# A change to a kernel

A Trainium2 kernel in raw Bass. Each change is traced through the code before it is run; then its result is given, and at the end why.

## The inputs

From the reference program:

~~~python
kernel_name = 'mk_gnn_preln_d2_gnn_r8_42a9e3'
~~~

The reference program's inputs, by name, type and shape:

~~~text
x: float32 [6250, 128]
src: int32 [106250]
dst: int32 [106250]
edge_attr_64: float32 [106250, 64]
edge_weight: float32 [106250]
L0_gnn_W: float32 [128, 128]
L0_gnn_b_lin: float32 [128]
L0_gnn_alpha: float32 [1, 4, 64]
L0_gnn_bias: float32 [128]
L1_gnn_We1: float32 [64, 128]
L1_gnn_be1: float32 [128]
L1_gnn_We2: float32 [128, 128]
L1_gnn_be2: float32 [128]
L1_gnn_Wt: float32 [1, 128]
L1_gnn_bt: float32 [128]
L1_gnn_Wn1: float32 [256, 128]
L1_gnn_bn1: float32 [128]
L1_gnn_Wn2: float32 [128, 128]
L1_gnn_bn2: float32 [128]
~~~

## The kernel

This version passes the check below. Parts that the changes do not touch are left out, as marked.

~~~python
from contextlib import ExitStack
import concourse.bass as bass
from concourse import mybir
from concourse.alu_op_type import AluOpType as ALU
P = 128
N = 6250
E = 106250
CH = 128
EC = 64
HEADS = 4
HC = CH // HEADS
# ... lines 12 to 19 stand in the diff
UB = 4
UNITS = -(-NB // UB)
EARLY = 3
TG = 4
GE = TG * P
RG = 8
HALF = RG // 2
GROUPS = -(-E // (GE * RG)) * RG
TILES = GROUPS * TG
ROUNDS = GROUPS // RG
EPAD = TILES * P
RT = RG * TG
ACCW = (N + P + P - 1) // P * P
# ... lines 33 to 38 left out
RING = 3 * RG
SPAN_SIZES = [HALF] + [RG] * (ROUNDS - 1) + [HALF]
SPANS = [(sum(SPAN_SIZES[:r]), z) for r, z in enumerate(SPAN_SIZES)]
TURNS = len(SPANS)
RAW_TURNS = 2
RAW = sum(SPAN_SIZES[:RAW_TURNS]) * TG
WORK = UNITS_A + RAW // UA
ZERO_PARTS = 5
LINE_TILES = [g * TG for g in range(28, GROUPS, 14)]
LINE_STEP = 15
LINE_TILES1 = [g * TG for g in range(LINE_STEP + 7, GROUPS, LINE_STEP)]
RAW1 = 8
RG1 = 12
# ... lines 52 to 58 stand in the diff
    ACT = mybir.ActivationFunctionType
    AX = mybir.AxisListType
    ds = bass.ds
    ctx = ExitStack()
    with ctx:
        ctx.enter_context(nc.allow_non_contiguous_dma(reason="columns of 128 numbers"))
        def sb(name, shape, dt=fp32, st=ctx):
            return st.enter_context(nc.sbuf_tensor(name, shape, dt))
        def sem(name):
            return ctx.enter_context(nc.semaphore(name))
        pair = [ctx.enter_context(nc.psum_tensor(f"pair{n}", [P, 2, 512], fp32)) for n in range(2)]
        upper = [ctx.enter_context(nc.psum_tensor(f"bank{n}", [P, 512], fp32)) for n in range(4, 8)]
        bank = [pair[n // 2][:, n % 2, :] for n in range(4)] + [b[:, :] for b in upper]
# ... lines 72 to 74 left out
        x_rows = sb("x_rows", [P, NB, CH])
# ... lines 76 to 78 left out
        acc = acc2[:, 0, :]
# ... lines 80 to 88 left out
        index = sb("index", [P, TILES], i32)
# ... lines 90 to 92 left out
        wn2 = sb("wn2", [P, CH])
        first_in, idx_in, dst_in, rel_done = (sem(n) for n in ("first_in", "idx_in", "dst_in", "rel_done"))
        with ExitStack() as st:
# ... lines 96 to 168 left out
            def converted(r):
                last = (SPANS[r][0] + SPANS[r][1]) * TG
                return UNITS_A + -(-last // UA)
            bias_in, biased, dn_used, set_done, sc = (
                sem(n) for n in ("bias_in", "biased", "dn_used", "set_done", "sc"))
            dn_in = [sem(f"dn_in{q}") for q in range(2)]
            (pen_ready, pen_turned, lg_kept, lg_turned, seg_ready, ends_turned, rows_ready, carry_turned, delta_ready, spread, shift_ready,
             top_ready, w_ready, w_turned, ew_ready, factor_done) = (
                sem(n) for n in ("pen_ready", "pen_turned", "lg_kept", "lg_turned", "seg_ready", "ends_turned", "rows_ready", "carry_turned",
                                 "delta_ready", "spread", "shift_ready", "top_ready", "w_ready", "w_turned", "ew_ready", "factor_done"))
            oh0, scaled0, agg0, acc0 = (sem(n) for n in ("oh0", "scaled0", "agg0", "acc0"))
            half_in = [sem(f"half_in{s}") for s in range(RING // HALF)]
            line_in = [sem(f"line_in{s}") for s in range(LINE_SLOTS)]
            line_index_in = sem("line_index_in")
# ... lines 183 to 185 left out
                return tiles(r) + 2
            def lines(r):
                return SH * pitch(r) - 2
# ... lines 189 to 195 stand in the diff
            def row_of(n):
                if n in LINE_TILES:
                    return rows_x[:, LINE_TILES.index(n) % LINE_SLOTS, :]
                return rows0[:, n % (RING * TG), :]
            def ring_parts(r):
                n, end = SPANS[r][0] * TG, (SPANS[r][0] + SPANS[r][1]) * TG
                cuts = sorted({n, end, *(x for x in range(n, end) if x % (RING * TG) == 0), *(x + d for x in LINE_TILES for d in (0, 1) if n <= x < end)})
                return list(zip(cuts, cuts[1:]))
# ... lines 204 to 208 left out
            def turned_cols(base, r):
                return bank[6][0:1, base:base + 2 * SH * pitch(r)].rearrange("o (w h n) -> o w h n", w=2, h=SH)[:, :, :, 0:tiles(r)]
            with nc.Block() as block:
                @block.sync
                def _(sp):
                    def load_x(c):
                        u0, u1 = X_PARTS[c]
                        b0, b1 = u0 * UA, min(u1 * UA, NB)
                        sp.dma_start(x_rows[:, b0:b1, :], a["x"][b0 * P:b1 * P, :].rearrange("(b p) c -> p b c", p=P)).then_inc(x_in[c], 16)
                    def halo(r):
                        at = sum(SH * pitch(q) for q in range(r))
                        sp.dma_start(dn[0:lines(r), r % 2, :], a["dst_halo"][at:at + lines(r), :]).then_inc(dn_in[r % 2], 16)
                    regs = [sp.alloc_register(f"line{q}") for q in range(BATCH)]
                    def line(j):
                        if j >= LINE_SLOTS:
                            sp.wait_ge(agg0, LINE_TILES[j - LINE_SLOTS] // TG + 1)
                        for o in range(0, P, BATCH):
                            sp.load(regs, line_index[0:1, j * P + o:j * P + o + BATCH])
                            for q, v in enumerate(regs):
                                row = sp.snap(v, min_val=0, max_val=N - 1)
                                sp.dma_start(rows_x[o + q:o + q + 1, j % LINE_SLOTS, :], table1[ds(row, 1), :]).then_inc(line_in[j % LINE_SLOTS], 16)
                    sp.dma_start(index[:, 0:RAW], a["src_tile"][:, 0:RAW]).then_inc(raw_idx_in, 16)
                    for c in range(len(X_PARTS)):
                        load_x(c)
                    sp.dma_start(index[:, RAW:], a["src_tile"][:, RAW:]).then_inc(idx_in, 16)
                    sp.dma_start(dst_first[:, :], a["dst_first"]).then_inc(first_in, 16)
                    sp.dma_start(dst_int[:, :], a["dst_tile"]).then_inc(dst_in, 16)
                    sp.dma_start(first_all[:, :], a["dst_first"].rearrange("o t -> (o t)").partition_broadcast(P)).then_inc(dst_in, 16)
                    sp.dma_start(bias_all[:, :], a["bias"].partition_broadcast(P)).then_inc(bias_in, 16)
                    sp.dma_start(wn2[:, :], a["Wn2"]).then_inc(w2_in, 16)
                    sp.dma_start(bn2_all[:, :], a["bn2"].partition_broadcast(P)).then_inc(w2_in, 16)
                    sp.dma_start(line_index[:, :], a["src_lines"]).then_inc(line_index_in, 16)
                    halo(0)
                    halo(1)
                    for w in range(UNITS_A):
                        b0, b1 = starts(w), starts(w) + size(w)
                        sp.wait_ge(logits_in, w + 1)
                        sp.dma_start(table1[b0 * P:b1 * P, :].rearrange("(b p) c -> p b c", p=P), feat[:, b0:b1, 0:RW]).then_inc(table_out, 16)
                    sp.wait_ge(line_index_in, 16)
                    sp.wait_ge(table_out, 16 * UNITS_A)
                    for j in range(len(LINE_TILES)):
                        line(j)
                    sp.wait_ge(w2_in, 32)
                @block.gpsimd
                def _(gp):
                    gp.memset(alpha_bd[:, :], 0.0).then_inc(const_set, 1)
                    gp.iota(iota_int[:, :], pattern=[[1, P]], base=0, channel_multiplier=0).then_inc(iota_done, 1)
                    gp.iota(iota_cint[:, :], pattern=[[1, 1]], base=0, channel_multiplier=1).then_inc(iota_done, 1)
                    gp.memset(ident[:, :], 0.0).then_inc(sel_done, 1)
                    gp.wait_ge(sel_done, 1)
                    gp.affine_select(out=ident[:, :], in_=ident[:, :], compare_op=ALU.not_equal, fill=1.0, base=0,
                                     pattern=[[-1, P]], channel_multiplier=1).then_inc(sel_done, 1)
                    gp.memset(eps_col[:, :], EPS).then_inc(sel_done, 1)
                    gp.wait_ge(raw_idx_in, 16)
                    for n in range(RAW):
                        gp.indirect_dma_start(rows0[:, n, 0:CH], None, a["x"],
                                              bass.IndirectOffsetOnAxis(index[:, n:n + 1], 0)).then_inc(half_in[n // (TG * HALF)], 16)
                    gp.wait_ge(idx_in, 16)
                    gp.wait_ge(table_out, 16 * UNITS_A)
                    for g in range(RAW // TG, GROUPS):
# ... lines 269 to 275 stand in the diff
                def _(dve):
                    regs = [dve.alloc_register(f"first0_{q}") for q in range(HALF * TG)]
# ... lines 278 to 293 left out
                    def statistics(w):
# ... lines 295 to 297 left out
                        if w >= UNITS_A:
                            for s in range(starts(w) // (TG * HALF), (starts(w) + size(w) - 1) // (TG * HALF) + 1):
                                dve.wait_ge(half_in[s], 16 * TG * HALF)
# ... lines 301 to 398 left out
                    def add(n, v):
# ... lines 400 to 428 left out
                    at = first_of(0)
# ... lines 430 to 432 left out
                    for r in range(1, TURNS + 1):
                        span = groups(r - 1)
                        for k, g in enumerate(span):
                            if k and k % HALF == 0:
                                at = first_of(g)
# ... lines 438 to 446 left out
                            logits_at, ends_at, carries_at, _ = parts_after(r)
# ... lines 448 to 454 left out
                        if r < TURNS:
                            at = first_of(groups(r)[0])
# ... lines 457 to 459 left out
                def _(pe):
# ... lines 461 to 468 left out
                    def turn(w):
# ... lines 470 to 472 left out
                        for j in range(size(w)):
                            last = pe.transpose(row_sums[w % 2][:, j * P:(j + 1) * P], normed[:, w % 2, j, :], ident[:, :])
                        last.then_inc(turned, 1)
                    def project(w):
# ... lines 477 to 481 left out
                        for j in range(size(w)):
                            last = pe.matmul(product(w)[:, j, :], feats_t[:, w % 2, j * P:(j + 1) * P], w0_ext[:, 0:width(w)], start=True, stop=True)
# ... lines 484 to 489 left out
                    def turn_own(w):
# ... lines 491 to 495 left out
                        for j in range(size(w)):
                            last = pe.transpose(row_sums[w % 2][:, j * P:(j + 1) * P], feat[:, starts(w) + j, 0:CH], ident[:, :])
# ... lines 498 to 501 left out
                    def turn_penalties(r):
                        n, step = lines(r), SH * pitch(r)
                        pe.wait_ge(pen_ready, r + 1)
                        for way in range(2):
                            last = pe.transpose(bank[6][0:1, way * step:way * step + n], row_pen[0:n, way:way + 1], ident[0:n, 0:n])
# ... lines 507 to 511 left out
                    def turn_row_ends(r):
                        n, step = lines(r), SH * pitch(r)
                        pe.wait_ge(seg_ready, r + 1)
                        for way, col in enumerate((P - 1, 0)):
                            last = pe.transpose(bank[6][0:1, (2 + way) * step:(2 + way) * step + n], seg_max[0:n, col:col + 1], ident[0:n, 0:n])
                        last.then_inc(ends_turned, 1)
                    def turn_carries(r):
                        n = lines(r)
                        pe.wait_ge(rows_ready, 2 * (r + 1))
                        for way in range(2):
                            last = pe.matmul(bank[7][0:n, way:way + 1], runs[SPANS[r][1]][:, way, 2 * way:2 * way + n], ident[0:1, 0:1], start=True, stop=True)
                        last.then_inc(carry_turned, 1)
                    def spread_delta(r):
                        pe.wait_ge(delta_ready, r + 1)
                        pe.wait_ge(shift_ready, r + 1)
                        for h in range(SH):
                            pe.matmul(bank[4][:, P:P + 1], select[:, h, :], delta[:, 1, h:h + 1], start=(h == 0), stop=(h == SH - 1))
                        for h in range(SH):
                            last = pe.matmul(bank[4][:, P + 1:P + 2], select_w[:, h, :], delta[:, 1, h:h + 1], start=(h == 0), stop=(h == SH - 1))
                        last.then_inc(spread, 1)
# ... lines 532 to 537 left out
                    def sum_group(r, g):
# ... lines 539 to 541 left out
                        pe.wait_ge(oh0, (g + 1) * TG)
                        if g >= 2:
                            pe.wait_ge(acc0, (g - 1) * TG)
# ... lines 545 to 550 stand in the diff
                        last.then_inc(agg0, 1)
                    turn_penalties(0)
                    turn_logits(0)
# ... lines 554 to 560 stand in the diff
                            sum_group(r - 1, g)
                            if r == TURNS:
                                continue
# ... lines 564 to 568 left out
                            if k == ends_at:
                                turn_row_ends(r)
                            if k == carries_at:
# ... lines 572 to 578 stand in the diff
                    act.wait_ge(const_set, 1)
                    for h in range(HEADS):
                        half = (h % 2) * 64
# ... lines 582 to 590 left out
                    def normalize(w):
# ... lines 592 to 594 left out
                        for j in range(size(w)):
                            at = w * UA + j
                            act.activation(normed[:, w % 2, j, :], taken(w)[:, j, :], ACT.Relu, scale=rstd0[:, at:at + 1],
                                           bias=shift0[:, at:at + 1]).then_inc(normed_in, 1)
# ... lines 599 to 643 left out
                    def halo(r):
                        at = sum(SH * pitch(q) for q in range(r))
                        act.wait_ge(dn_used, r - 1)
                        act.dma_start(dn[0:lines(r), r % 2, :], a["dst_halo"][at:at + lines(r), :]).then_inc(dn_in[r % 2], 16)
# ... lines 648 to 657 left out
                    def factors(r):
                        act.wait_ge(spread, r + 1)
                        act.activation(factor[:, :], bank[4][:, P:P + 1], ACT.Exp).then_inc(factor_done, 1)
                        act.activation(factor_w[:, :], bank[4][:, P + 1:P + 2], ACT.Exp).then_inc(factor_done, 1)
                    def scale_group(r, g):
                        for t in range(TG):
                            for h in range(SH):
                                row = row_of(g * TG + t)[:, h * HC:(h + 1) * HC]
                                act.activation(row, row, ACT.Copy, scale=edge_w[:, r % 2, (g - SPANS[r][0]) * TG + t, h:h + 1]).then_inc(scaled0, 1)
                    keep_logits(0)
# ... lines 668 to 679 stand in the diff
                                keep_logits(r + 1)
                        if r < TURNS - 2:
                            keep_logits(r + 1)
        with ExitStack() as st:
            sums_t = sb("sums_t", [P, NB, LCOL + SH], st=st)
            top = sb("top", [P, NB, HEADS], st=st)
            den = sb("den", [P, NB, HEADS], st=st)
            parts = sb("parts", [P, 2, NB, HEADS], st=st)
# ... lines 688 to 694 stand in the diff
            mean_var = sb("mean_var", [P, WORK1 * UB, 2], st=st)
            std1 = sb("std1", [P, WORK1 * UB + 1], st=st)
            rstd1 = sb("rstd1", [P, WORK1 * UB], st=st)
            shift1 = sb("shift1", [P, WORK1 * UB], st=st)
# ... lines 699 to 704 stand in the diff
            be1 = sb("be1", [P, 1], st=st)
            be2 = sb("be2", [P, 1], st=st)
            wt = sb("wt", [P, 1], st=st)
            bt = sb("bt", [P, 1], st=st)
            ea = sb("ea", [EC, 2, HALF * GE], st=st)
            ts = sb("ts", [P, 2, HALF * GE], st=st)
# ... lines 711 to 716 stand in the diff
             rstd_done, norm1, hrelu1, turned1_s, relu1_s, proj1, rows1, x1_out) = (
                sem(n) for n in ("b_in", "sw_t", "b_chain", "e_in", "e_done", "s_t", "cb_ready", "ca_ready", "owned", "own", "cleared", "sums_kept", "parted",
                                 "mixed", "moments_done", "mean1", "std_done1", "rstd_done", "norm1", "hrelu1", "turned1_s", "relu1_s", "proj1", "rows1",
                                 "x1_out"))
            table1_out = [sem(f"table1_out{q}") for q in range(PROJ_SLOTS)]
            count_kept = sem("count_kept")
            own_scale, sum_scale = parts[:, 1], parts[:, 0]
            gathered = [sem(f"gathered{k}") for k in range(RG1)]
            w1_in, base1, oh1, h1, r1, h2, gt, efd, z1, radd, r2, agg1, acc1 = (
                sem(n) for n in ("w1_in", "base1", "oh1", "h1", "r1", "h2", "gt", "efd", "z1", "radd", "r2", "agg1", "acc1"))
            ea_in = [sem(f"ea_in{h}") for h in range(2)]
# ... lines 728 to 733 stand in the diff
                return v[:, blocks(u), 0:n].unsqueeze(3).broadcast_to([P, upto(u + 1) - upto(u), n, HC])
            def upto(u):
                return min(u * UB, NB)
            def blocks(u):
                return slice(upto(u), upto(u + 1))
            def each(u):
                return range(upto(u), upto(u + 1))
            def members(u):
                return len(each(u)) if u < UNITS else UB
            def before(u):
                return sum(members(v) for v in range(u))
            def held(u):
                return slice(u * UB, u * UB + members(u))
            def taken1(u):
                return x_rows[:, blocks(u), :] if u < UNITS else rows[:, u - UNITS]
            def normed_of(u):
                return feat[:, blocks(u), 0:CH] if u < UNITS else normed1[:, u % 2]
            def given1(u):
                return proj[:, u % PROJ_SLOTS, 0:members(u), :] if u < UNITS else rows[:, u - UNITS]
            def psum_rows(b, u):
# ... lines 754 to 761 stand in the diff
                @block.sync
                def _(sp):
                    sp.dma_start(bn1_all[:, :], a["bn1"].partition_broadcast(P)).then_inc(b_in, 16)
# ... lines 765 to 767 left out
                    sp.dma_start(wn1b[:, :], a["Wn1"][CH:, :]).then_inc(w1_in, 16)
                    for col, name in ((be1, "be1"), (be2, "be2"), (bt, "bt")):
# ... lines 770 to 775 stand in the diff
                            sp.wait_ge(h1, HALF * (q - 1))
                            sp.wait_ge(gt, HALF * (q - 1))
                        sp.dma_start(ea[:, q % 2, :], a["ea_t"][:, e0:e0 + HALF * GE]).then_inc(ea_in[q % 2], 16)
                        sp.dma_start(ts[:, q % 2, :], a["ts"][e0:e0 + HALF * GE].partition_broadcast(P)).then_inc(ts_in[q % 2], 16)
                    regs = [sp.alloc_register(f"line1_{q}") for q in range(BATCH)]
                    def line(j, o):
                        sp.load(regs, line_index1[0:1, j * P + o:j * P + o + BATCH])
                        for q, v in enumerate(regs):
                            row = sp.snap(v, min_val=0, max_val=N - 1)
                            sp.dma_start(rows_y[o + q:o + q + 1, j % LINE_SLOTS, :], table2[ds(row, 1), :]).then_inc(line1_in[j % LINE_SLOTS], 16)
                    def rows_of(table, u):
                        return table[upto(u) * P:upto(u + 1) * P, :].rearrange("(b p) c -> p b c", p=P)
                    load(0)
                    load(1)
                    for u in range(UNITS):
                        sp.wait_ge(mixed, u + 1)
                        sp.dma_start(rows_of(table3, u), x_rows[:, blocks(u), :]).then_inc(x1_out, 16)
                    for u in range(UNITS):
                        sp.wait_ge(rows1, u + 1)
                        sp.dma_start(rows_of(table2, u), given1(u)).then_inc(table1_out[u % PROJ_SLOTS], 16)
                    sp.wait_ge(line_index1_in, 16)
                    for q in range(PROJ_SLOTS):
                        sp.wait_ge(table1_out[q], 16 * len(range(q, UNITS, PROJ_SLOTS)))
                    loaded = 2
                    for j, n in enumerate(LINE_TILES1):
                        if j >= LINE_SLOTS:
                            sp.wait_ge(radd, LINE_TILES1[j - LINE_SLOTS] // TG + 1)
                        for b, o in enumerate(range(0, P, BATCH)):
                            if loaded * HALF < GROUPS and (loaded - 1) * HALF <= (j * LINE_STEP + b * LINE_STEP * BATCH // P):
                                load(loaded)
                                loaded += 1
# ... lines 807 to 812 stand in the diff
                        mine = feat[:, blocks(u), 0:SH * HC]
                        gp.wait_ge(cb_ready, 1 if u < EARLY else 2)
                        gp.tensor_tensor(heads(mine), heads(mine), per_head(own_scale, u, SH), ALU.mult).then_inc(owned, 1)
                        gp.wait_ge(owned, u + 1)
                        gp.tensor_tensor(x_rows[:, blocks(u), 0:SH * HC], x_rows[:, blocks(u), 0:SH * HC], mine, ALU.add).then_inc(own, 1)
# ... lines 818 to 824 stand in the diff
                        own_term(u)
                    gp.wait_ge(x1_out, 16 * UNITS)
                    for g in range(RAW1):
                        gather(g, table3)
                    for q in range(PROJ_SLOTS):
                        gp.wait_ge(table1_out[q], 16 * len(range(q, UNITS, PROJ_SLOTS)))
                    for g in range(RAW1, GROUPS):
                        if g >= RG1:
                            gp.wait_ge(radd, g - RG1 + 1)
                        gather(g, table2)
                def skewed(parts, after=None):
                    for s in range(GROUPS + 3):
                        for lag, part_of in parts:
                            if 0 <= s - lag < GROUPS:
                                part_of(s - lag)
                        if after:
                            after(s)
                @block.tensor
                def _(pe):
                    def turn_stats(u):
                        if u >= 4:
                            pe.wait_ge(sums_kept, u - 3)
                        for j, b in enumerate(each(u)):
                            last = pe.transpose(bank[4 + u % 4][:, j * P:(j + 1) * P], acc_w[:, b * P:(b + 1) * P], ident[:, :])
                        last.then_inc(sw_t, 1)
                    def turn_sums(u):
                        if u >= 4:
                            pe.wait_ge(parted, u - 3)
                        for j, b in enumerate(each(u)):
                            last = pe.transpose(bank[u % 4][:, j * P:(j + 1) * P], acc[:, b * P:(b + 1) * P], ident[:, :])
                        last.then_inc(s_t, 1)
                    def turn(u):
# ... lines 857 to 859 left out
                        for j in range(members(u)):
                            last = pe.transpose(bank[2 + u % 2][:, j * P:(j + 1) * P], normed_of(u)[:, j, :], ident[:, :])
                        last.then_inc(turned1_s, 1)
                    def project(u):
# ... lines 864 to 866 left out
                        for j in range(members(u)):
                            last = pe.matmul(bank[4 + u % 2][:, j * P:(j + 1) * P], turned1[:, u % 2, j * P:(j + 1) * P], wn1a[:, :], start=True, stop=True)
# ... lines 869 to 880 left out
                    def first_product(g):
                        if g % HALF == 0:
                            pe.wait_ge(ea_in[g // HALF % 2], 16 * (g // RG + 1))
                        if g >= 2:
                            pe.wait_ge(r1, g - 1)
                        pe.matmul(bank[g % 2][:, :], we1[:, :], ea[:, g // HALF % 2, edges(g)], start=True, stop=True).then_inc(h1, 1)
                    def second_product(g):
# ... lines 888 to 891 left out
                    def third_product(g):
# ... lines 893 to 895 left out
                        if g >= 2:
                            pe.wait_ge(radd, g - 1)
                        for t in range(TG):
                            last = pe.matmul(bank[4 + g % 2][:, t * P:(t + 1) * P], ef[:, g % 2, t * P:(t + 1) * P], wn1b[:, :], start=True, stop=True)
                        last.then_inc(z1, 1)
                    def aggregate(g):
                        pe.wait_ge(r2, g + 1)
# ... lines 903 to 912 stand in the diff
                        s = slice(upto(u0), upto(u1))
                        act.wait_ge(e_in, 2 if u0 == 0 else 4)
                        act.activation(parts[:, :, s, :], parts[:, :, s, :], ACT.Exp).then_inc(e_done, 1)
                    def clear(u):
                        act.wait_ge(s_t, u + 1)
                        m = members(u)
                        act.activation(acc[:, upto(u) * P:upto(u + 1) * P].rearrange("p (m c) -> p m c", c=P), iota_row[:, :].unsqueeze(1).broadcast_to([P, m, P]),
# ... lines 920 to 924 left out
                    def normalize(u):
# ... lines 926 to 928 left out
                        for j in range(members(u)):
                            at = u * UB + j
                            act.activation(normed_of(u)[:, j, :], taken1(u)[:, j, :], ACT.Relu, scale=rstd1[:, at:at + 1],
                                           bias=shift1[:, at:at + 1]).then_inc(hrelu1, 1)
# ... lines 933 to 940 left out
                    act.activation(std1[:, WORK1 * UB:], eps_col[:, :], ACT.Sqrt).then_inc(cleared, 1)
# ... lines 942 to 953 left out
                    def relu_hidden(g):
# ... lines 955 to 958 left out
                    def time_gate(g):
                        if g % HALF == 0:
                            act.wait_ge(ts_in[g // HALF % 2], 16 * (g // RG + 1))
                        if g >= 2:
                            act.wait_ge(efd, g - 1)
                        act.activation(gate[:, g % 2], ts[:, g // HALF % 2, edges(g)], ACT.Sigmoid, bias=bt[:, 0:1], scale=wt[:, 0:1]).then_inc(gt, 1)
                    def relu_message(g):
                        act.wait_ge(radd, g + 1)
# ... lines 967 to 973 stand in the diff
                    def link(ins):
                        n[0] += 1
                        ins.then_inc(b_chain, 1)
                        dve.wait_ge(b_chain, n[0])
                    def gather_stats(u):
                        dve.wait_ge(sw_t, u + 1)
                        dve.tensor_reduce(sums_t[:, blocks(u), 0:LCOL], psum_rows(bank[4 + u % 4], u).rearrange("p b (t c) -> p b c t", t=TG)[:, :, 0:LCOL, :],
                                          AX.X, ALU.add).then_inc(sums_kept, 1)
                    def maxima_of(u0, u1):
                        s = slice(upto(u0), upto(u1))
# ... lines 984 to 1058 left out
                    dve.wait_ge(x1_out, 16 * UNITS)
                    dve.wait_ge(cleared, UNITS + 1)
                    regs = [dve.alloc_register(f"first1_{q}") for q in range(HALF * TG)]
                    dve.wait_ge(w1_in, 16 * 7)
                    def masks(g):
# ... lines 1064 to 1068 left out
                    def gated(g):
# ... lines 1070 to 1073 left out
                        dve.scalar_tensor_tensor(ef[:, g % 2], bank[2 + g % 2][:, :], be2[:, 0:1], gate[:, g % 2], ALU.add, ALU.mult).then_inc(efd, 1)
                    def add_sender(g):
                        dve.wait_ge(z1, g + 1)
                        dve.wait_ge(gathered[g % RG1], fetched(g))
                        if g < RAW1:
                            dve.wait_ge(rows1, UNITS + g + 1)
# ... lines 1080 to 1092 stand in the diff
                        if g % HALF == 0:
                            dve.load(regs, dst_first[0:1, g * TG:(g + HALF) * TG])
                            at[0] = [dve.snap(r, min_val=0, max_val=N) for r in regs]
                        dve.wait_ge(agg1, g + 1)
                        for t in range(TG):
                            v = at[0][g % HALF * TG + t]
                            if g or t:
                                dve.wait_ge(acc1, g * TG + t)
                            dve.tensor_tensor(acc[:, ds(v, P)], acc[:, ds(v, P)], bank[6 + g % 2][:, t * P:(t + 1) * P], ALU.add).then_inc(acc1, 1)
                    def base(s):
                        b, k = divmod(s, HALF)
                        if b < NB and k == 0:
                            dve.tensor_tensor(x_rows[:, b, :], x_rows[:, b, :], feat[:, b, 0:CH], ALU.add).then_inc(base1, 1)
# ... lines 1106 to 1148 stand in the diff
    from concourse.bass_utils import run_bass_kernel_spmd
    def arr(name):
        return np.ascontiguousarray(np.asarray(inputs[name]))
    def padded(v, shape, fill=0):
        full = np.full(shape, fill, v.dtype)
        full[tuple(slice(0, s) for s in v.shape)] = v
        return full
    src = padded(arr("src"), (EPAD,))
    dst = padded(arr("dst"), (EPAD,), N)
    line = np.full((EPAD + 2,), -1, dst.dtype)
    line[1:EPAD + 1] = dst
    halo = np.stack([line[n * P:n * P + P + 2] for n in range(TILES)])
    halo = np.concatenate([padded(halo[g * TG:(g + z) * TG], (z * TG + 2, P + 2)) for g, z in SPANS for _ in range(SH)])
    feed = {
        "x": padded(arr("x"), (NPAD, CH)),
        "src_tile": np.ascontiguousarray(src.reshape(TILES, P).T),
# ... lines 1165 to 1170 stand in the diff
        "ts": padded(arr("edge_weight"), (EPAD,)),
        "W": arr("L0_gnn_W"), "b_lin": arr("L0_gnn_b_lin"), "alpha": arr("L0_gnn_alpha"), "bias": arr("L0_gnn_bias"),
        "We1": arr("L1_gnn_We1"), "be1": arr("L1_gnn_be1"), "We2": arr("L1_gnn_We2"), "be2": arr("L1_gnn_be2"),
# ... lines 1174 to 1182 left out
    out = nc.dram_tensor("out_0", (N, CH), fp32, kind="ExternalOutput").ap()
    table1 = nc.dram_tensor("table1", (NPAD, RW), fp32, kind="Internal").ap()
    table2 = nc.dram_tensor("table2", (NPAD, CH), fp32, kind="Internal").ap()
# ... lines 1186 to 1188 left out
~~~

## The check

Each version is built for the chip and then run in the instruction-level simulator with its race detector on. The run must end, and the outputs must be finite and agree with the reference within bounds. A version can fail by a data race, a semaphore race, a deadlock, NaN or inf, wrong values, a read of memory that it has not written, or a refusal by the build. The simulator fills memory that was never written with NaN and refuses most reads of bytes that still belong to an earlier tile.

## Change 1, to the kernel above

~~~diff
--- before.py
+++ after.py
@@ -12,8 +12,6 @@
 SH = 2
 NB = (N + P - 1) // P
 NPAD = NB * P
-CB = 7
-CHUNKS = NB // CB
 UA = 3
 UNITS_A = -(-NB // UA)
 X_PARTS = [(0, 1), (1, 2), (2, 4), (4, 6), (6, 8), (8, 11), (11, 14), (14, UNITS_A)]
@@ -52,7 +50,16 @@
 WORK1 = UNITS + RAW1
 PROJ_SLOTS = 3
 LINE_SLOTS = 3
+EMPTY = range(-(-E // P), TILES)
 BATCH = 16
+ENDS = [max(0, N - max(0, E - (g + 1) * GE)) // P if g < GROUPS - 1 else NB for g in range(GROUPS)]
+FIRST_END = next(g for g in range(GROUPS) if ENDS[g] > 0)
+PARTS = GROUPS - FIRST_END
+CUTS = [0] + ENDS[FIRST_END:]
+assert all(0 < y - x <= TG for x, y in zip(CUTS, CUTS[1:]))
+ACT_ROWS = 4
+ACT_STEP = P // ACT_ROWS
+ACT_TILES = [g * TG for g in range(ACT_STEP + 2, GROUPS, ACT_STEP)]
 assert sum(SPAN_SIZES) == GROUPS and all(z % HALF == 0 for z in SPAN_SIZES)
 def gnn_layers(nc, a, out, table1, table2, table3):
     fp32, bf16, i32 = mybir.dt.float32, mybir.dt.bfloat16, mybir.dt.int32
@@ -189,7 +196,7 @@
             def groups(r):
                 return range(SPANS[r][0], SPANS[r][0] + SPANS[r][1])
             def gathered_until(g):
-                own = [n for n in range((g // HALF + 1) * HALF * TG) if n // TG % RING // HALF == g % RING // HALF and n not in LINE_TILES]
+                own = [n for n in range((g // HALF + 1) * HALF * TG) if n // TG % RING // HALF == g % RING // HALF and n not in LINE_TILES and n not in EMPTY]
                 return 16 * len(own)
             def line_total(j):
                 return 16 * P * (j // LINE_SLOTS + 1)
@@ -269,7 +276,7 @@
                         if g >= RING:
                             gp.wait_ge(agg0, g - RING + 1)
                         for n in range(g * TG, (g + 1) * TG):
-                            if n not in LINE_TILES:
+                            if n not in LINE_TILES and n not in EMPTY:
                                 gp.indirect_dma_start(rows0[:, n % (RING * TG), :], None, table1,
                                                       bass.IndirectOffsetOnAxis(index[:, n:n + 1], 0)).then_inc(half_in[g % RING // HALF], 16)
                 @block.vector
@@ -545,6 +552,8 @@
                         for t in range(TG):
                             pe.matmul(stat_sums[g % 2][t * Q4:t * Q4 + LCOL, t * P:(t + 1) * P], edge_w[:, r % 2, k * TG + t, :], onehot[:, g % 2, t, :],
                                       start=True, stop=True)
+                        if k == 0:
+                            spread_delta(r)
                         pe.wait_ge(scaled0, (g + 1) * TG * SH)
                         for t in range(TG):
                             last = pe.matmul(row_sums[g % 2][:, t * P:(t + 1) * P], row_of(g * TG + t)[:, 0:CH], onehot[:, g % 2, t, :], start=True, stop=True)
@@ -554,7 +563,6 @@
                     turn_row_ends(0)
                     turn_carries(0)
                     turn_weights(0)
-                    spread_delta(0)
                     for r in range(1, TURNS + 1):
                         span = groups(r - 1)
                         for k, g in enumerate(span):
@@ -572,7 +580,6 @@
                                 turn_carries(r)
                             if k == weights_at:
                                 turn_weights(r)
-                                spread_delta(r)
                 @block.scalar
                 def _(act):
                     act.dma_start(w0[:, :], a["W"]).then_inc(w_in, 16)
@@ -668,12 +675,13 @@
                     for r in range(TURNS):
                         exponentials(r)
                         keep_weights(r)
-                        factors(r)
-                        if r == 0:
-                            halo(2)
                         act.wait_ge(ew_ready, 2 * (r + 1))
                         for k, g in enumerate(groups(r)):
                             scale_group(r, g)
+                            if k == 0:
+                                factors(r)
+                                if r == 0:
+                                    halo(2)
                             if k == HALF - 1 and r + 3 < TURNS:
                                 halo(r + 3)
                             if r == TURNS - 2 and k == parts_after(r + 1)[0]:
@@ -688,7 +696,6 @@
             bn1_all = sb("bn1_all", [P, CH], st=st)
             wn1a = sb("wn1a", [P, CH], st=st)
             part = sb("part", [P, 2, UB, CH], st=st)
-            normed1 = sb("normed1", [P, 2, UB, CH], st=st)
             turned1 = sb("turned1", [P, 2, UB * P], st=st)
             proj = sb("proj", [P, PROJ_SLOTS, UB, CH], st=st)
             moments = sb("moments", [P, WORK1 * UB, 6], st=st)
@@ -699,6 +706,8 @@
             rows = acc_w[:, 0:RG1 * GE].rearrange("p (k t c) -> p k t c", k=RG1, t=TG)
             rows_y = sb("rows_y", [P, LINE_SLOTS, CH], st=st)
             line_index1 = sb("line_index1", [1, len(LINE_TILES1) * P], i32, st)
+            rows_z = sb("rows_z", [P, 2, CH], st=st)
+            act_index = sb("act_index", [1, len(ACT_TILES) * P], i32, st)
             we1 = sb("we1", [EC, CH], st=st)
             we2 = sb("we2", [P, CH], st=st)
             wn1b = sb("wn1b", [P, CH], st=st)
@@ -711,6 +720,7 @@
             hidden = sb("hidden", [P, 2, GE], st=st)
             gate = sb("gate", [P, 2, GE], st=st)
             ef = sb("ef", [P, 2, GE], st=st)
+            normed1 = ef[:, :, :].rearrange("p k (m c) -> p k m c", c=CH)
             pre = sb("pre", [P, 2, TG, P], st=st)
             msg = sb("msg", [P, 2, TG, P], st=st)
             (b_in, sw_t, b_chain, e_in, e_done, s_t, cb_ready, ca_ready, owned, own, cleared, sums_kept, parted, mixed, moments_done, mean1, std_done1,
@@ -728,6 +738,8 @@
             ts_in = [sem(f"ts_in{h}") for h in range(2)]
             line1_in = [sem(f"line1_in{h}") for h in range(LINE_SLOTS)]
             line_index1_in, line_added = sem("line_index1_in"), sem("line_added")
+            f_done, o_done, o_out = sem("f_done"), sem("o_done"), sem("o_out")
+            act_index_in, act_in = sem("act_index_in"), [sem(f"act_in{h}") for h in range(2)]
             def heads(v):
                 return v.rearrange("p b (h c) -> p b h c", c=HC)
             def per_head(v, u, n):
@@ -754,8 +766,13 @@
                 return b[:, 0:members(u) * P].rearrange("p (m c) -> p m c", c=CH)
             def line_of(g):
                 return LINE_TILES1.index(g * TG) if g * TG in LINE_TILES1 else None
+            def act_line_of(g):
+                return ACT_TILES.index(g * TG) if g * TG in ACT_TILES else None
             def fetched(g):
-                return sum(16 * (TG if line_of(v) is None else TG - 1) for v in range(g % RG1, g + 1, RG1))
+                return 16 * sum(n not in LINE_TILES1 and n not in ACT_TILES and n not in EMPTY
+                                for v in range(g % RG1, g + 1, RG1) for n in range(v * TG, (v + 1) * TG))
+            def closed(i):
+                return slice(CUTS[i], CUTS[i + 1])
             def edges(g):
                 return slice(g % HALF * GE, (g % HALF + 1) * GE)
             with nc.Block() as block:
@@ -770,6 +787,7 @@
                         sp.dma_start(col[:, :], a[name].rearrange("(c o) -> c o", o=1)).then_inc(w1_in, 16)
                     sp.dma_start(wt[:, :], a["Wt"].rearrange("o c -> c o")).then_inc(w1_in, 16)
                     sp.dma_start(line_index1[:, :], a["src_lines1"]).then_inc(line_index1_in, 16)
+                    sp.dma_start(act_index[:, :], a["src_act"]).then_inc(act_index_in, 16)
                     def load(q):
                         e0 = q * HALF * GE
                         if q >= 2:
@@ -807,6 +825,14 @@
                             line(j, o)
                     for q in range(loaded, GROUPS // HALF):
                         load(q)
+                    for i in range(PARTS):
+                        b0, b1 = CUTS[i], CUTS[i + 1]
+                        full = min(b1, N // P)
+                        sp.wait_ge(o_done, i + 1)
+                        sp.dma_start(out[b0 * P:full * P, :].rearrange("(b p) c -> p b c", p=P), x_rows[:, b0:full, :]).then_inc(o_out, 16)
+                        if full < b1:
+                            sp.dma_start(out[full * P:N, :], x_rows[0:N - full * P, full, :]).then_inc(o_out, 16)
+                    sp.wait_ge(o_out, 16 * (PARTS + 1))
                 @block.gpsimd
                 def _(gp):
                     def own_term(u):
@@ -818,7 +844,7 @@
                     def gather(g, table):
                         for t in range(TG):
                             n = g * TG + t
-                            if n not in LINE_TILES1:
+                            if n not in LINE_TILES1 and n not in ACT_TILES and n not in EMPTY:
                                 gp.indirect_dma_start(rows[:, g % RG1, t, :], None, table,
                                                       bass.IndirectOffsetOnAxis(index[:, n:n + 1], 0)).then_inc(gathered[g % RG1], 16)
                     for u in range(UNITS):
@@ -903,10 +929,21 @@
                         pe.wait_ge(oh1, (g + 1) * TG)
                         if g >= 2:
                             pe.wait_ge(acc1, (g - 1) * TG)
+                        if g >= FIRST_END + 2:
+                            pe.wait_ge(o_done, g - FIRST_END - 1)
                         for t in range(TG):
                             last = pe.matmul(bank[6 + g % 2][:, t * P:(t + 1) * P], msg[:, g % 2, t, :], onehot[:, g % 2, t, :], start=True, stop=True)
                         last.then_inc(agg1, 1)
-                    skewed(((0, first_product), (1, second_product), (2, third_product), (3, aggregate)))
+                    def last_product(s):
+                        g = s - 4
+                        if g < FIRST_END:
+                            return
+                        pe.wait_ge(acc1, (g + 1) * TG)
+                        for j, b in enumerate(range(CUTS[g - FIRST_END], CUTS[g - FIRST_END + 1])):
+                            last = pe.matmul(bank[6 + g % 2][:, j * P:(j + 1) * P], acc[:, b * P:(b + 1) * P], wn2[:, :], start=True, stop=True)
+                        last.then_inc(f_done, 1)
+                    skewed(((0, first_product), (1, second_product), (2, third_product), (3, aggregate)), last_product)
+                    last_product(GROUPS + 3)
                 @block.scalar
                 def _(act):
                     def exponentials(u0, u1):
@@ -967,7 +1004,21 @@
                         if g >= 2:
                             act.wait_ge(agg1, g - 1)
                         act.activation(msg[:, g % 2], pre[:, g % 2], ACT.Relu).then_inc(r2, 1)
-                    skewed(((0, relu_hidden), (0, time_gate), (2, relu_message)))
+                    regs = [act.alloc_register(f"line2_{q}") for q in range(ACT_ROWS)]
+                    act.wait_ge(act_index_in, 16)
+                    for q in range(PROJ_SLOTS):
+                        act.wait_ge(table1_out[q], 16 * len(range(q, UNITS, PROJ_SLOTS)))
+                    def fetch(s):
+                        j, o = s // ACT_STEP, s % ACT_STEP * ACT_ROWS
+                        if j >= len(ACT_TILES):
+                            return
+                        if o == 0 and j >= 2:
+                            act.wait_ge(radd, ACT_TILES[j - 2] // TG + 1)
+                        act.load(regs, act_index[0:1, j * P + o:j * P + o + ACT_ROWS])
+                        for q, v in enumerate(regs):
+                            row = act.snap(v, min_val=0, max_val=N - 1)
+                            act.dma_start(rows_z[o + q:o + q + 1, j % 2, :], table2[ds(row, 1), :]).then_inc(act_in[j % 2], 16)
+                    skewed(((0, relu_hidden), (0, time_gate), (2, relu_message)), fetch)
                 @block.vector
                 def _(dve):
                     n = [0]
@@ -1080,13 +1131,18 @@
                         if g >= 2:
                             dve.wait_ge(r2, g - 1)
                         z = bank[4 + g % 2][:, :].rearrange("p (t c) -> p t c", t=TG)
-                        j = line_of(g)
-                        if j is None:
+                        j, i = line_of(g), act_line_of(g)
+                        if i is not None:
+                            dve.wait_ge(act_in[i % 2], 16 * P * (i // 2 + 1))
+                            dve.tensor_tensor(pre[:, g % 2, 0:1], z[:, 0:1], rows_z[:, i % 2:i % 2 + 1, :], ALU.add).then_inc(line_added, 1)
+                            dve.wait_ge(line_added, sum(LINE_TILES1[q] < g * TG for q in range(len(LINE_TILES1))) + i + 1)
+                            dve.tensor_tensor(pre[:, g % 2, 1:TG], z[:, 1:TG], rows[:, g % RG1, 1:TG], ALU.add).then_inc(radd, 1)
+                        elif j is None:
                             dve.tensor_tensor(pre[:, g % 2], z, rows[:, g % RG1], ALU.add).then_inc(radd, 1)
                         else:
                             dve.wait_ge(line1_in[j % LINE_SLOTS], 16 * P * (j // LINE_SLOTS + 1))
                             dve.tensor_tensor(pre[:, g % 2, 0:1], z[:, 0:1], rows_y[:, j % LINE_SLOTS:j % LINE_SLOTS + 1, :], ALU.add).then_inc(line_added, 1)
-                            dve.wait_ge(line_added, j + 1)
+                            dve.wait_ge(line_added, j + sum(n < g * TG for n in ACT_TILES) + 1)
                             dve.tensor_tensor(pre[:, g % 2, 1:TG], z[:, 1:TG], rows[:, g % RG1, 1:TG], ALU.add).then_inc(radd, 1)
                     at = [None]
                     def add(g):
@@ -1106,43 +1162,20 @@
                         if b < NB and k == 2:
                             dve.wait_ge(base1, 2 * b + 1)
                             dve.scalar_tensor_tensor(x_rows[:, b, :], bn2_all[:, :], count[:, b:b + 1], x_rows[:, b, :], ALU.mult, ALU.add).then_inc(base1, 1)
-                    skewed(((2, masks), (1, gated), (2, add_sender), (3, add)), base)
-                    dve.wait_ge(acc1, TILES)
-                    dve.wait_ge(base1, 2 * NB)
-        f_done, o_done = sem("f_done"), sem("o_done")
-        o_out = [sem(f"o_out{c}") for c in range(CHUNKS)]
-        with nc.Block() as block:
-            @block.tensor
-            def _(pe):
-                for c in range(CHUNKS):
-                    if c >= 2:
-                        pe.wait_ge(o_done, 2 * (c - 1))
-                    for b in range(CB):
-                        last = pe.matmul(bank[c % 2 * 2 + b // 4][:, b % 4 * P:(b % 4 + 1) * P],
-                                         acc[:, (c * CB + b) * P:(c * CB + b + 1) * P], wn2[:, :], start=True, stop=True)
-                        if b % 4 == 3 or b == CB - 1:
-                            last.then_inc(f_done, 1)
-            @block.vector
-            def _(dve):
-                for c in range(CHUNKS):
-                    for j, (b0, m) in enumerate(((0, 4), (4, 3))):
-                        dve.wait_ge(f_done, 2 * c + j + 1)
-                        at = slice(c * CB + b0, c * CB + b0 + m)
-                        dve.tensor_tensor(x_rows[:, at, :], bank[c % 2 * 2 + j][:, 0:m * P].rearrange("p (m c) -> p m c", m=m),
-                                          x_rows[:, at, :], ALU.add).then_inc(o_done, 1)
-            @block.sync
-            def _(sp):
-                for c in range(CHUNKS):
-                    sp.wait_ge(o_done, 2 * (c + 1))
-                    n0 = c * CB * P
-                    full = min(CB, (N - n0) // P)
-                    sp.dma_start(out[n0:n0 + full * P, :].rearrange("(b p) c -> p b c", p=P),
-                                 x_rows[:, c * CB:c * CB + full, :]).then_inc(o_out[c], 16)
-                    if full < CB:
-                        rest = N - n0 - full * P
-                        sp.dma_start(out[n0 + full * P:N, :], x_rows[0:rest, c * CB + full, :]).then_inc(o_out[c], 16)
-                for c in range(CHUNKS):
-                    sp.wait_ge(o_out[c], 32 if (c + 1) * CB * P > N else 16)
+                    def output(s):
+                        base(s)
+                        g = s - 4
+                        if g < FIRST_END:
+                            return
+                        if g == FIRST_END:
+                            dve.wait_ge(base1, 2 * NB)
+                        i = g - FIRST_END
+                        m = CUTS[i + 1] - CUTS[i]
+                        dve.wait_ge(f_done, i + 1)
+                        dve.tensor_tensor(x_rows[:, closed(i), :], bank[6 + g % 2][:, 0:m * P].rearrange("p (m c) -> p m c", m=m), x_rows[:, closed(i), :],
+                                          ALU.add).then_inc(o_done, 1)
+                    skewed(((2, masks), (1, gated), (2, add_sender), (3, add)), output)
+                    output(GROUPS + 3)
 def kernel(**inputs):
     import numpy as np
     import concourse.bacc as bacc
@@ -1165,6 +1198,7 @@
         "dst_tile": np.ascontiguousarray(dst.reshape(TILES, P).T),
         "src_lines": np.ascontiguousarray(src.reshape(TILES, P)[LINE_TILES]).reshape(1, -1),
         "src_lines1": np.ascontiguousarray(src.reshape(TILES, P)[LINE_TILES1]).reshape(1, -1),
+        "src_act": np.ascontiguousarray(src.reshape(TILES, P)[ACT_TILES]).reshape(1, -1),
         "dst_first": np.ascontiguousarray(dst.reshape(TILES, P)[:, 0]).reshape(1, TILES),
         "dst_halo": np.ascontiguousarray(halo),
         "ea_t": np.ascontiguousarray(padded(arr("edge_attr_64"), (EPAD, EC)).T),
~~~

### Trace

1. Hunks in order.
- Constants: `CB`, `CHUNKS` go; `EMPTY`, `ENDS`, `FIRST_END`, `PARTS`, `CUTS`, `ACT_TILES` come.
- Layer 0: `gathered_until` and the gpsimd gathers skip `EMPTY` (`rows0`, `half_in`).
- Layer 0: `spread_delta(r)` (bank 4, `spread`) moves into `sum_group` at k == 0. `factors(r)` and `halo(2)` move behind the first `scale_group`.
- Layer 1 memory: `normed1` becomes a view of `ef`; `rows_z` and `act_index` are new.
- Semaphores: `f_done`, `o_done`, one `o_out`, `act_index_in`, `act_in[2]`. `fetched` is rewritten.
- sync: loads `act_index`, stores `out` in parts. gpsimd: `gather` skips more tiles.
- tensor: `last_product` in banks 6/7. scalar: `fetch`. vector: third branch in `add_sender`, `output`. The closing block is removed. Host: `src_act`.

2. Constants. GROUPS = 26*8 = 208, TILES = 832, NB = 49. 106250/128 = 830.08, so `EMPTY` is {831}. `ENDS` first exceeds 0 when (g+1)*512 >= 100128, so `FIRST_END` = 195 with value 352//128 = 2. Then come 6, 10, ..., 42, 46 (g = 206: 5984//128 = 46) and 49. The differences are 2, 4, ..., 4, 3, so the assert holds and PARTS = 13.

3. Is a block really closed after group g? R = E-(g+1)*512 edges remain. With dst sorted and every node present, the next dst is at least N-R. E is 17*N, and the kernel's 128-wide windows from `dst_first` already need such density. So later `acc[:, ds(v, P)]` writes start at or above the closed columns. The input generator is not printed. On this premise the tensor engine's reads of closed blocks and the vector engine's later adds touch different bytes.

4. Skipped tile 831, layer 0. Its slot 831 % 96 = 63 held tile 735 (group 183, t = 3, not a line tile), so it is written and finite. Is the rescale of that slot ordered after group 183's matmul? Gathers 828 to 830 follow `gp.wait_ge(agg0, g - RING + 1)` = 184, and the half's count includes them. All 831's edges have dst N, so they land in column 6250, which is not output. In layer 1 the slot is 207 % 12 = 3, t = 3, written by group 195. It is finite again and goes to column N.

5. `fetched` counts exactly the tiles that `gather` issues: both exclude LINE_TILES1, ACT_TILES and EMPTY. The ACT groups are 34, 66, 98, 130, 162, 194. The line groups are 22, 37, 52, 67, 82, 97, ..., 187, 202. They do not overlap.

6. `fetch`. s = 0..31 brings the 128 rows of group 34, 4 per step, and `add_sender(34)` runs at s = 36. s = 64 waits `radd` >= 35, and s = 160..191 serves group 194. `act_in[0]` needs 2048, 4096, 6144; each next batch on a slot starts only after the previous one was waited for and read. The queue does not promise completion order, but each wait is for the slot's full total. `table2` is complete through the three `table1_out` waits, and the index through `act_index_in`. A DMA from the scalar queue without cast is legal. Can those waits hang? They need table stores whose `rows1` producers are in left-out lines; the stores come before sync's `radd` waits, and nothing printed makes them need the later scalar loop.

7. `line_added`. Group 22 waits 0+0+1 = 1; group 34: 1+0+1 = 2; group 37: 1+1+1 = 3; group 52: 2+1+1 = 4. All match the running total. `rows_z[:, i % 2:i % 2 + 1, :]` is [P,1,CH], matching `z[:, 0:1]`. One operand is PSUM, one SBUF, which is legal.

8. Alias `normed1`/`ef`: 2*512 floats, viewed [P,2,4,CH]. Could `gated(0)` overwrite unit 20's input before its transpose? The efd inputs are `bank[2]` from `second_product(0)` and `gate` from `time_gate(0)`. The transposes of all units precede `first_product` in tensor order, and the Trainium skill's TensorE page states matmuls complete in program order. The wait lines of `gated` are left out, but it must wait for that product to read it.

9. Space: 4096 bytes freed by `normed1`; 1024 + 3072 = 4096 added. Net zero. Semaphores: 9 replaced by 6.

10. `last_product`. At s = 199 tensor runs `aggregate(196)` in bank 6, then product 195 in bank 7 after `acc1` >= 784, so group 195's sums are read and added. At s = 200 `aggregate(197)` takes bank 7 after `o_done` >= 1. `aggregate(198)` takes bank 6 after `o_done` >= 2, and `aggregate(207)` waits `o_done` >= 11, part i = 10, which is group 205, also bank 7. The bank parity is right.

11. Deadlock there? Vector s = 199: `add(196)` needs `agg1` >= 197, given before product 195. Then `output` needs `f_done` >= 1, whose `acc1` was given at s = 198. The last calls at s = 211 handle g = 207: `acc1` >= 832 from vector s = 210, then `f_done` >= 13. No cycle closes.

12. Removed block's waits. `acc1` >= TILES is replaced by the per-group wait. `base1` >= 98 is waited at the first output; `base` ends at s = 194, before s = 199. Output stores wait `o_done`. There are 13 stores plus one of 106 rows (6250-6144), 14 in all, matching `16 * (PARTS + 1)`. `wn2` was waited for in the first block.

13. Layer 0 move. Tensor in `sum_group(r, first)` reaches `spread_delta(r)` before the `scaled0` wait, so scalar's `factors(r)` after `scale_group` is not in a cycle with it. If vector waited `factor_done` before giving the first one-hots there would be a hang; those lines are left out, and nothing printed shows it.

14. Bank 4: `factors(r)` reads it after the first scaling, so tensor after k = 0 no longer implies that read is done. From k = 1 the `scaled0` wait implies it again. As the next writer of bank 4 only `turn_logits(r+1)` could interfere. `keep_logits(r+1)` stands later on scalar than `factors(r)`, and `lg_kept` presumably gates the turn. The line itself is left out. `factor` itself is now written later than before, so its reuse is no tighter. `halo(2)` still precedes `halo(3)` (k = 3) and keeps its `dn_used` wait.

15. Forecast: every printed count and bank turn closes. The riskiest new access is `last_product` into banks 6/7 beside the running adds, closed by `pe.wait_ge(acc1, (g + 1) * TG)` and `pe.wait_ge(o_done, g - FIRST_END - 1)`. The remaining doubt is the moved `spread_delta`, whose partners are unseen. The version is expected to pass.

Verdict before the run: it passes the check (chance of passing: 77 in 100).

### Result

The version passed the check. It also gave the right result on a Trainium2 chip.

## Why change 1 passed

A near version failed with a data race:

~~~text
RaceCondition: Single-core race (core 0)
READ(table2) without proper synchronization with prior op WRITE(table2) that updates table1_out1 to 64, but this READ only waited on table1_out1 >= 48. Both are SDMA packets (numbered per (queue, engine) ring, over the whole run, in the order their producers registered them): prior is packets on HWDGE queue of SP (qSPDynamicHW) engines 0,1,2,3,4,5,6,7,8,9,10,11,12,13,14,15 (#1738 on engine 0); current is packets on HWDGE queue of Activation (qActDynamicHW) engines 0 (#39 on engine 0): different DMA queues, and nothing but a waited semaphore orders packets across queues. Remedy: wait the earlie [cut]
[cut]
~~~

From that version to this one:

~~~diff
--- before.py
+++ after.py
@@ -1007,4 +1007,6 @@
                     regs = [act.alloc_register(f"line2_{q}") for q in range(ACT_ROWS)]
                     act.wait_ge(act_index_in, 16)
+                    for q in range(PROJ_SLOTS):
+                        act.wait_ge(table1_out[q], 16 * len(range(q, UNITS, PROJ_SLOTS)))
                     def fetch(s):
                         j, o = s // ACT_STEP, s % ACT_STEP * ACT_ROWS
~~~

Most exposed is the scalar engine's new read of `table2` in `fetch`. The table's stores are issued on the sync queue by `sp.dma_start(rows_of(table2, u), given1(u)).then_inc(table1_out[u % PROJ_SLOTS], 16)`. With `UNITS` = 13 and `PROJ_SLOTS` = 3, the slots get 5, 4 and 4 stores, so the full counts are 80, 64 and 64.

The near version lacked only the scalar engine's loop `act.wait_ge(table1_out[q], 16 * len(range(q, UNITS, PROJ_SLOTS)))`. Its message names a write that takes `table1_out1` to 64, which is unit 10's store, and a read on the Activation queue that had waited only for 48, the total after unit 7. The wait for 48 likely stands in the left-out vector lines, as a guard on reusing a `proj` slot.

This version waits for 80, 64 and 64 before the first row fetch. The deciding rule is in the message, "nothing but a waited semaphore orders packets across queues", and the Trainium skill's DMA page agrees: a DMA that reads what another wrote needs a wait for that DMA's full completion count. The sync and gpsimd readers of `table2` already carry the same waits. This version also ran correctly on the chip.

The trace in hindsight. The forecast was right. Step 6 decided it: "`table2` is complete through the three `table1_out` waits" names the loop whose absence made the near version race. Step 15 ranked `last_product` as riskiest; its waits recount correctly, but the near run concerns the `table2` fetch. Steps 8, 13 and 14 rested on left-out lines, with "`lg_kept` presumably gates the turn" a guess, and step 3 on an unprinted input property. For the tested input, the pass leaves no deadlock, race or wrong value from the moved `spread_delta`, the `normed1` view of `ef`, or the closed blocks.

To carry over. When a change gives another DMA queue reads of a DRAM table, check that its issuing engine waits, itself or through an engine that did, for the final total of every semaphore the table's stores raise; a smaller wait kept for slot reuse does not cover the last stores.
